# GpSimd start-up order: zero fills of the attention operand buffers, the first layer norm's inverse standard deviation, and the wait ahead of the first weight split

A Trainium2 kernel in raw Bass, reviewed for correctness before it was run.

## The reference

~~~python
import numpy as np
import jax
import jax.numpy as jnp
def _softmax(x, axis=-1):
    return jax.nn.softmax(x, axis=axis)
def _gelu(x):
    return jax.nn.gelu(x, approximate=True)
def _silu(x):
    return jax.nn.silu(x)
def _sigmoid(x):
    return jax.nn.sigmoid(x)
def _layernorm(x, axis=-1, eps=1e-05):
    m = jnp.mean(x, axis=axis, keepdims=True)
    v = jnp.var(x, axis=axis, keepdims=True)
    return (x - m) / jnp.sqrt(v + eps)
def _scatter_add(tgt, idx, src, axis=0):
    return tgt.at[idx].add(src)
def _segment_sum(src, seg, n):
    return jax.ops.segment_sum(src, seg, n)
kernel_name = 'mk_decoder_preln_d1_seqx_r8_6e1b73'
def setup_inputs(seed: int=0):
    np.random.seed(seed)
    _w = jnp.asarray
    def _rec_inputs():
        import jax
        import jax.numpy as jnp
        _rk = jax.random.key(seed)
        x = -0.0003929 + 0.9999 * jax.random.normal(jax.random.fold_in(_rk, 1), (8, 128, 512), jnp.float32)
        _lenS = 128 - jax.random.randint(jax.random.fold_in(_rk, 7), (8,), 0, max(1, 128 // 4) + 1, jnp.int32)
        _lenS2 = 128 - jax.random.randint(jax.random.fold_in(_rk, 8), (8,), 0, max(1, 128 // 4) + 1, jnp.int32)
        _ctx_4096P = jax.random.normal(jax.random.fold_in(_rk, 11), (8, 16, 512), jnp.float32)
        _ctx_4096c = jax.random.dirichlet(jax.random.fold_in(_rk, 511), 0.3 * jnp.ones((16,), jnp.float32), (8, 128))
        _ctx_4096t = jnp.einsum('bsk,bkd->bsd', _ctx_4096c, _ctx_4096P)
        _ctx_4096t = _ctx_4096t * jax.lax.rsqrt(jnp.mean(jnp.square(_ctx_4096t)) + 1e-12) * 0.953939
        ctx_4096 = 2.81802e-05 + 1.00001 * (_ctx_4096t + 0.3 * jax.random.normal(jax.random.fold_in(_rk, 611), (8, 128, 512), jnp.float32))
        itok_BxS2_0_2047 = jax.random.randint(jax.random.fold_in(_rk, 12), (8, 128), 0, 256, jnp.int32)
        return (x, ctx_4096, itok_BxS2_0_2047)
    x, ctx_4096, itok_BxS2_0_2047 = _rec_inputs()
    def _L0_attn_setup():
        import jax, jax.numpy as jnp
        import numpy as np
        D_MODEL, N_HEADS, LATENT, ROPE = (512, 128, 64, 64)
        HEAD_DIM = D_MODEL // N_HEADS
        B, S = (2, 128)
        key = jax.random.key(seed)
        ks = jax.random.split(key, 9)
        def w(k, i, o):
            return jax.random.normal(k, (i, o), dtype=jnp.float32) * (1.0 / np.sqrt(i))
        return {'x': jax.random.normal(ks[0], (B, S, D_MODEL), dtype=jnp.float32), 'Wq_down': w(ks[1], D_MODEL, LATENT), 'Wq_up': w(ks[2], LATENT, N_HEADS * HEAD_DIM), 'Wq_rope': w(ks[3], D_MODEL, N_HEADS * ROPE), 'Wkv_down': w(ks[4], D_MODEL, LATENT), 'Wk_up': w(ks[5], LATENT, N_HEADS * HEAD_DIM), 'Wv_up': w(ks[6], LATENT, N_HEADS * HEAD_DIM), 'Wk_rope': w(ks[7], D_MODEL, ROPE), 'Wo': w(ks[8], N_HEADS * HEAD_DIM, D_MODEL)}
    _L0_attn_all = _L0_attn_setup()
    _L0_attn_in = {k: v for k, v in _L0_attn_all.items() if k in ('Wq_down', 'Wq_up', 'Wq_rope', 'Wkv_down', 'Wk_up', 'Wv_up', 'Wk_rope', 'Wo')}
    del _L0_attn_all
    def _L0_xattn_setup():
        import jax, jax.numpy as jnp
        import numpy as np
        HIDDEN = 512
        N_HEADS = 32
        N_KV_HEADS = 8
        HEAD_DIM = HIDDEN // N_HEADS
        N_REP = N_HEADS // N_KV_HEADS
        ROPE_THETA = 10000.0
        B, S = (2, 256)
        def _rotate_half(x):
            x1, x2 = jnp.split(x, 2, axis=-1)
            return jnp.concatenate((-x2, x1), axis=-1)
        def _rope_cos_sin(position_ids):
            inv_freq = 1.0 / ROPE_THETA ** (jnp.arange(0, HEAD_DIM, 2, dtype=jnp.float32) / HEAD_DIM)
            freqs = position_ids[..., None].astype(jnp.float32) * inv_freq
            emb = jnp.concatenate((freqs, freqs), axis=-1)
            return (jnp.cos(emb)[:, None, :, :], jnp.sin(emb)[:, None, :, :])
        key = jax.random.key(seed)
        ks = jax.random.split(key, 9)
        sc = 1.0 / np.sqrt(HIDDEN)
        query = jax.random.normal(ks[0], (B, S, HIDDEN), jnp.float32)
        key_t = jax.random.normal(ks[1], (B, S, HIDDEN), jnp.float32)
        value = jax.random.normal(ks[2], (B, S, HIDDEN), jnp.float32)
        position_ids = jnp.sort(jax.random.randint(ks[3], (B, S), 0, S), axis=-1)
        Wq = jax.random.normal(ks[4], (HIDDEN, N_HEADS * HEAD_DIM), jnp.float32) * sc
        Wk = jax.random.normal(ks[5], (HIDDEN, N_KV_HEADS * HEAD_DIM), jnp.float32) * sc
        Wv = jax.random.normal(ks[6], (HIDDEN, N_KV_HEADS * HEAD_DIM), jnp.float32) * sc
        Wo = jax.random.normal(ks[7], (N_HEADS * HEAD_DIM, HIDDEN), jnp.float32) * sc
        return {'query': query, 'key': key_t, 'value': value, 'position_ids': position_ids, 'Wq': Wq, 'Wk': Wk, 'Wv': Wv, 'Wo': Wo}
    _L0_xattn_all = _L0_xattn_setup()
    _L0_xattn_in = {k: v for k, v in _L0_xattn_all.items() if k in ('Wq', 'Wk', 'Wv', 'Wo')}
    del _L0_xattn_all
    def _L0_ffn_setup():
        import jax, jax.numpy as jnp
        import numpy as np
        B, S, D_IN, D_OUT = (2, 256, 512, 512)
        E, K, R = (8, 2, 16)
        SCALING = 32.0 / 16.0
        key = jax.random.key(seed)
        ks = jax.random.split(key, 6)
        x = jax.random.normal(ks[0], (B, S, D_IN), dtype=jnp.float32)
        gate_w = jax.random.normal(ks[1], (E, D_IN), dtype=jnp.float32) * 0.02
        base_w = jax.random.normal(ks[2], (D_OUT, D_IN), dtype=jnp.float32) * 0.02
        base_b = jax.random.normal(ks[3], (D_OUT,), dtype=jnp.float32) * 0.02
        lora_A = jax.random.normal(ks[4], (E, R, D_IN), dtype=jnp.float32) * 0.02
        lora_B = jax.random.normal(ks[5], (E, D_OUT, R), dtype=jnp.float32) * 0.02
        return {'x': x, 'gate_w': gate_w, 'base_w': base_w, 'base_b': base_b, 'lora_A': lora_A, 'lora_B': lora_B}
    _L0_ffn_all = _L0_ffn_setup()
    _L0_ffn_in = {k: v for k, v in _L0_ffn_all.items() if k in ('gate_w', 'base_w', 'base_b', 'lora_A', 'lora_B')}
    del _L0_ffn_all
    return {'x': x, 'ctx_4096': ctx_4096, 'itok_BxS2_0_2047': itok_BxS2_0_2047, 'L0_attn_Wq_down': _L0_attn_in['Wq_down'], 'L0_attn_Wq_up': _L0_attn_in['Wq_up'], 'L0_attn_Wq_rope': _L0_attn_in['Wq_rope'], 'L0_attn_Wkv_down': _L0_attn_in['Wkv_down'], 'L0_attn_Wk_up': _L0_attn_in['Wk_up'], 'L0_attn_Wv_up': _L0_attn_in['Wv_up'], 'L0_attn_Wk_rope': _L0_attn_in['Wk_rope'], 'L0_attn_Wo': _L0_attn_in['Wo'], 'L0_xattn_Wq': _L0_xattn_in['Wq'], 'L0_xattn_Wk': _L0_xattn_in['Wk'], 'L0_xattn_Wv': _L0_xattn_in['Wv'], 'L0_xattn_Wo': _L0_xattn_in['Wo'], 'L0_ffn_gate_w': _L0_ffn_in['gate_w'], 'L0_ffn_base_w': _L0_ffn_in['base_w'], 'L0_ffn_base_b': _L0_ffn_in['base_b'], 'L0_ffn_lora_A': _L0_ffn_in['lora_A'], 'L0_ffn_lora_B': _L0_ffn_in['lora_B']}
def reference(x, ctx_4096, itok_BxS2_0_2047, L0_attn_Wq_down, L0_attn_Wq_up, L0_attn_Wq_rope, L0_attn_Wkv_down, L0_attn_Wk_up, L0_attn_Wv_up, L0_attn_Wk_rope, L0_attn_Wo, L0_xattn_Wq, L0_xattn_Wk, L0_xattn_Wv, L0_xattn_Wo, L0_ffn_gate_w, L0_ffn_base_w, L0_ffn_base_b, L0_ffn_lora_A, L0_ffn_lora_B):
    import jax
    import jax.numpy as jnp
    def _L0_attn_ref(x, Wq_down, Wq_up, Wq_rope, Wkv_down, Wk_up, Wv_up, Wk_rope, Wo):
        import jax, jax.numpy as jnp
        import numpy as np
        D_MODEL, N_HEADS, LATENT, ROPE = (512, 128, 64, 64)
        HEAD_DIM = D_MODEL // N_HEADS
        B, S = (2, 128)
        b, s, _ = x.shape
        c_q = x @ Wq_down
        c_kv = x @ Wkv_down
        q_c = (c_q @ Wq_up).reshape(b, s, N_HEADS, HEAD_DIM)
        q_r = (x @ Wq_rope).reshape(b, s, N_HEADS, ROPE)
        k_c = (c_kv @ Wk_up).reshape(b, s, N_HEADS, HEAD_DIM)
        v_c = (c_kv @ Wv_up).reshape(b, s, N_HEADS, HEAD_DIM)
        k_r = x @ Wk_rope
        scale = jnp.asarray((HEAD_DIM + ROPE) ** 0.5, x.dtype)
        scores = (jnp.einsum('bqhd,bkhd->bhqk', q_c, k_c) + jnp.einsum('bqhd,bkd->bhqk', q_r, k_r)) / scale
        attn = jax.nn.softmax(scores, axis=-1)
        out = jnp.einsum('bhqk,bkhd->bqhd', attn, v_c)
        out = out.reshape(b, s, N_HEADS * HEAD_DIM)
        return out @ Wo
    def _L0_xattn_ref(query, key, value, position_ids, Wq, Wk, Wv, Wo):
        import jax, jax.numpy as jnp
        import numpy as np
        HIDDEN = 512
        N_HEADS = 32
        N_KV_HEADS = 8
        HEAD_DIM = HIDDEN // N_HEADS
        N_REP = N_HEADS // N_KV_HEADS
        ROPE_THETA = 10000.0
        B, S = (2, 256)
        def _rotate_half(x):
            x1, x2 = jnp.split(x, 2, axis=-1)
            return jnp.concatenate((-x2, x1), axis=-1)
        def _rope_cos_sin(position_ids):
            inv_freq = 1.0 / ROPE_THETA ** (jnp.arange(0, HEAD_DIM, 2, dtype=jnp.float32) / HEAD_DIM)
            freqs = position_ids[..., None].astype(jnp.float32) * inv_freq
            emb = jnp.concatenate((freqs, freqs), axis=-1)
            return (jnp.cos(emb)[:, None, :, :], jnp.sin(emb)[:, None, :, :])
        nb, q_len, _ = query.shape
        q = jnp.einsum('bse,ef->bsf', query, Wq).reshape(nb, q_len, N_HEADS, HEAD_DIM).transpose(0, 2, 1, 3)
        k = jnp.einsum('bse,ef->bsf', key, Wk).reshape(nb, q_len, N_KV_HEADS, HEAD_DIM).transpose(0, 2, 1, 3)
        v = jnp.einsum('bse,ef->bsf', value, Wv).reshape(nb, q_len, N_KV_HEADS, HEAD_DIM).transpose(0, 2, 1, 3)
        cos, sin = _rope_cos_sin(position_ids)
        q = q * cos + _rotate_half(q) * sin
        k = k * cos + _rotate_half(k) * sin
        k = jnp.repeat(k, N_REP, axis=1)
        v = jnp.repeat(v, N_REP, axis=1)
        scale = 1.0 / jnp.sqrt(jnp.asarray(HEAD_DIM, q.dtype))
        scores = jnp.einsum('bhqd,bhkd->bhqk', q, k) * scale
        probs = jax.nn.softmax(scores, axis=-1)
        ctx = jnp.einsum('bhqk,bhkd->bhqd', probs, v)
        ctx = ctx.transpose(0, 2, 1, 3).reshape(nb, q_len, N_HEADS * HEAD_DIM)
        return jnp.einsum('bsf,fe->bse', ctx, Wo)
    def _L0_ffn_ref(x, gate_w, base_w, base_b, lora_A, lora_B):
        import jax, jax.numpy as jnp
        import numpy as np
        B, S, D_IN, D_OUT = (2, 256, 512, 512)
        E, K, R = (8, 2, 16)
        SCALING = 32.0 / 16.0
        gate_logits = jnp.einsum('bsd,ed->bse', x, gate_w)
        weights, selected = jax.lax.top_k(gate_logits, K)
        weights = jax.nn.softmax(weights.astype(jnp.float32), axis=2).astype(x.dtype)
        result = jnp.einsum('bsd,od->bso', x, base_w) + base_b
        w_full = jnp.sum(jax.nn.one_hot(selected, E, dtype=x.dtype) * weights[..., None], axis=2)
        low = jnp.einsum('bsd,erd->ebsr', x, lora_A)
        lora_out = jnp.einsum('ebsr,eor,bse->bso', low, lora_B, w_full)
        result = result + SCALING * lora_out
        return result
    x = x + _L0_attn_ref(_layernorm(x, axis=-1), L0_attn_Wq_down, L0_attn_Wq_up, L0_attn_Wq_rope, L0_attn_Wkv_down, L0_attn_Wk_up, L0_attn_Wv_up, L0_attn_Wk_rope, L0_attn_Wo)
    x = x + _L0_xattn_ref(_layernorm(x, axis=-1), ctx_4096, ctx_4096, itok_BxS2_0_2047, L0_xattn_Wq, L0_xattn_Wk, L0_xattn_Wv, L0_xattn_Wo)
    x = x + _L0_ffn_ref(_layernorm(x, axis=-1), L0_ffn_gate_w, L0_ffn_base_w, L0_ffn_base_b, L0_ffn_lora_A, L0_ffn_lora_B)
    return x
_drawn_inputs = setup_inputs
def setup_inputs(seed=0):
    import zlib
    import numpy as np
    out = dict(_drawn_inputs(seed))
    spreads = {}
    factors = {'L0_ffn_base_b': 3.738}
    for name, (base, spread) in spreads.items():
        noise = np.random.default_rng([zlib.crc32(name.encode()), seed]).standard_normal(out[name].shape)
        drawn = base * np.exp(spread * noise) if base else spread * noise
        out[name] = jnp.asarray(drawn.astype(out[name].dtype))
    for name, factor in factors.items():
        out[name] = (out[name] * factor).astype(out[name].dtype)
    return out
~~~

## The kernel before

This version passed the check below.

Parts that the change does not touch are left out, as marked.

~~~python
import math
from contextlib import ExitStack
import concourse.bass as bass
from concourse import mybir
F32 = mybir.dt.float32
F16 = mybir.dt.float16
I32 = mybir.dt.int32
ALU = mybir.AluOpType
ACT = mybir.ActivationFunctionType
AX = mybir.AxisListType
P = 128
B, S, DM = 8, 128, 512
TOK = B * S
KT = DM // P
HALF = TOK // 2
EPS = 1e-5
WS = 256.0
H, HD, RD, LAT = 128, 4, 64, 64
GH = 4
NG = H // GH
HT = H // KT
GW = GH * RD
CR = 3 * HD
CROW = RD
MROW = RD + GH * CR
MS = 16.0
ATT_SCALE = float(HD + RD) ** -0.5
VC = HD + 1
XH, NKV, XD_, THETA = 32, 8, 16, 10000.0
REP = XH // NKV
HF = XD_ // 2
XT_H = P // XD_
XS = float(XD_) ** -0.5
XVC = XD_ + 1
KW = NKV * XD_
XROW = P // 2
X3 = 3 * XD_
UQ, UC = XT_H // 2, XT_H // 2 + XT_H // REP
NU = B * KT
TWO_PI = (6.28125, 0.0019340515136718750, 1.2556659146e-06)
MAGIC = 1.5 * 2 ** 23
E, R, SCALING = 8, 16, 2.0
AG = E * R + E
def build(nc, x, ctxT, pos, wdkr, wup, wqr, wo, xwq, xwkv, xwo, bw, ag, lb, bb, out):
    es = ExitStack()
    with es:
        def sem(name):
            return es.enter_context(nc.semaphore(name))
# ... lines 49 to 60 left out
        mv = sb("mv", [P, 3, B, 2])
        rstd = sb("rstd", [P, 3, B])
        power = sb("power", [P, 1])
        wscale = sb("wscale", [P, 1, 1])
        wo_sb = sb("wo_sb", [P, KT, DM])
# ... lines 66 to 89 left out
        QC = sb("QC", [P, 2, 2, GH, HALF], F16)
        t2_at = top[0]
        QS = sb("QS", [P, 2, 2, GH, HALF], F16)
        KC = sb("KC", [P, 2, TOK], F16)
        KS = sb("KS", [P, TOK], F16)
        pr_at = top[0]
        PR = sb("PR", [P, B, GH * S])
        v_at = top[0]
        V = sb("V", [P, B, H, VC])
        Vg = sb("Vg", [P, 2, B, 32])
        os_at = top[0]
        OS = sb("OS", [P, 2, GH * S])
# ... lines 102 to 118 left out
        CS = sb("CS", [P, 2, TOK], F16)
        assert top[0] <= os_at + 2 * GH * S * 4
        top[0] = end1 - 4 * KT * TOK * 2
        U = sb("U", [P, KT, TOK])
        SU = sb("SU", [P, KT, TOK])
# ... lines 124 to 152 left out
        KQ = sb("KQ", [P, 2, UC, S], F16)
        xvz = sb("xvz", [P, B, NKV, 32])
        xm = sb("xm", [P, 4, REP])
        XP = sb("XP", [P, 4, REP, S])
        XPT = sb("XPT", [P, 4, REP, S])
        OW = sb("OW", [P, 2 * S])
        rz = sb("rz", [P, XT_H])
        O2 = sb("O2", [P, 2, DM])
        O2h = sb("O2h", [P, 2, KT, S], F16)
        O2l = sb("O2l", [P, 2, KT, S], F16)
        ex = sb("ex", [P, E])
        mx = sb("mx", [P, 1])
        gt = sb("gt", [P, E, E])
        eq = sb("eq", [P, E, E])
        rank = sb("rank", [P, E])
        low = sb("low", [P, 2, AG])
        lowT = sb("lowT", [P, 2, S])
        assert top[0] <= end1 - 4 * KT * TOK * 2
        PS = es.enter_context(nc.psum_tensor("PS", [P, 8, 512], F32))
        PT16 = PS[:, 0, :].bitcast(F16)
        YD = nc.dram_tensor("q_content_parts", [H, CR, TOK], F16, kind="Internal").ap()
        XD = nc.dram_tensor("k_content_parts", [H, CR, TOK], F16, kind="Internal").ap()
        OD = nc.dram_tensor("head_outputs", [NG, GH * VC, GH, B, S], F32, kind="Internal").ap()
        s_x = [sem(f"x_in{b}") for b in range(B)]
        s_wd, s_up, s_wo = sem("wd_in"), sem("up_in"), sem("wo_in")
        s_zero, s_id = sem("zeroed"), sem("ident_ready")
        s_con = sem("constants")
        s_dch, s_pch = sem("dve_chain"), sem("pool_chain")
        s_wdh, s_wds = sem("wd_high"), sem("wd_split")
        s_c, s_ce, s_cl, s_kc = sem("c_ready"), sem("c_high"), sem("c_low"), sem("k_copied")
        s_u, s_uh, s_ul, s_uv = sem("up_ready"), sem("up_high"), sem("up_low"), sem("v_out")
        s_yx = [sem("content_stored0"), sem("content_stored1")]
        s_w = [sem("w_in0"), sem("w_in1")]
        s_ws = sem("w_split")
        s_vg = sem("vg_ready")
        s_q, s_qh, s_ql = sem("q_ready"), sem("q_high"), sem("q_low")
        s_y = [sem("y_in0"), sem("y_in1")]
        s_a, s_m, s_mt, s_me = sem("a_ready"), sem("max_ready"), sem("mT_ready"), sem("mT_out")
        s_md = [sem("m_in0"), sem("m_in1")]
        s_qd = [sem("qs_in0"), sem("qs_in1")]
        s_b, s_e, s_pv, s_oe = sem("b_ready"), sem("exp_ready"), sem("pv_ready"), sem("o_out")
        s_od = [sem("o_stored0"), sem("o_stored1")]
        s_ud = [sem(f"u_in{T}") for T in range(KT)]
        s_un, s_o1, s_x1 = sem("u_norm"), sem("o1_ready"), sem("x1_ready")
        s_out = sem("stored")
        s_wx, s_ctx, s_pos, s_ffn = sem("xw_in"), [sem(f"ctx_in{k}") for k in range(KT)], sem("pos_in"), sem("ffn_in")
        s_red, s_sc = sem("angles_ready"), sem("sincos_ready")
        s_kw, s_kvh, s_kvl = sem("kvw_in"), sem("ctx_high"), sem("ctx_low")
        s_kv, s_kvo, s_kvr, s_kx = sem("kv_ready"), sem("kv_out"), sem("k_roped"), sem("k_spread")
        s_xh, s_xl = sem("weights_high"), sem("weights_low")
        n_var = [sem(f"var_ready{n}") for n in range(3)]
        n_sd = [sem(f"rstd_ready{n}") for n in range(3)]
        n_xn = [sem(f"normed{n}") for n in range(3)]
        n_tp = [sem(f"normed_turned{n}") for n in range(3)]
        n_th = [sem(f"normed_high{n}") for n in range(3)]
        n_tl = [sem(f"normed_low{n}") for n in range(3)]
        s_xq, s_xqp, s_xqr = sem("xq_ready"), sem("xq_read"), sem("xq_roped")
        s_xvz, s_ow, s_bk = sem("xv_zeros"), sem("xo_copied"), sem("xo_turned")
        s_xqa, s_qst, s_kst = sem("xq_added"), sem("xq_high"), sem("xk_parts")
        s_xt, s_kq = sem("kq_turned"), sem("kq_out")
        s_s, s_xm, s_ex, s_pt = sem("xs_ready"), sem("xmax_ready"), sem("xexp_ready"), sem("pT_ready")
        s_pe = [sem("pT_out0"), sem("pT_out1")]
        s_xo, s_xon = sem("xo_ready"), sem("xo_out")
        s_ot, s_oT, s_oTl, s_o2, s_x2 = sem("oT_ready"), sem("oT_high"), sem("oT_low"), sem("o2_ready"), sem("x2_ready")
        s_xb, s_lg, s_ge = sem("bias_added"), sem("low_ready"), sem("low_out")
        s_gx, s_gy = sem("gate_ready"), sem("gate_exp")
        s_lw, s_lt, s_lT, s_f, s_x3 = sem("low_weighted"), sem("lowT_ready"), sem("lowT_out"), sem("ffn_ready"), sem("x3_ready")
        bF = (6, 7)
        EARLY = 6
        FIRST, LAST = -2 * KT, (B + 3) * KT - 3
        bQ, bA, bB, bM, bO = (0, 1), (2, 3), (4, 5), 6, 7
        def base_bank(v):
            return bF[1] if v < B - 2 else 2 + v % 2
        bT = (0, 1, 6, 7)
        block = es.enter_context(nc.Block())
        def latents(CS, KS):
            return [(CS[:, w], 2 + t, RD * w, t) for w in range(2) for t in range(2)] + \
                [(KS, 4 + t, RD * t, t) for t in range(2)]
        def steps(eng, step, first, last, before, after):
            for g in before:
                step(g, g % 2)
            with eng.Fori(0, (last - first + 1) // 2) as i:
                step(2 * i + first, 1)
                step(2 * i + first + 1, 0)
            for g in after:
                step(g, g % 2)
        @block.sync
        def _(sp):
            for b in range(B):
                sp.dma_start(xs[:, b, :], x[b]).then_inc(s_x[b], 16)
            sp.dma_start(wd_raw[:], wdkr).then_inc(s_wd, 16)
            sp.dma_start(posi[:], pos).then_inc(s_pos, 16)
            sp.dma_start(kvw_raw[:], xwkv).then_inc(s_kw, 16)
            for k in range(KT):
                sp.dma_start(ctx_raw[:, k], ctxT[:, k]).then_inc(s_ctx[k], 16)
            sp.dma_start(up[:], wup).then_inc(s_up, 16)
            for g in range(2):
                sp.dma_start(Wraw[:, g], wqr[g]).then_inc(s_w[g], 16)
            sp.dma_start(wo_sb[:], wo).then_inc(s_wo, 16)
            sp.dma_start(wx_raw[:], xwq).then_inc(s_wx, 16)
            for t, d in ((xwo_sb, xwo), (bw_raw, bw), (ag_raw, ag)):
                sp.dma_start(t[:], d).then_inc(s_ffn, 16)
            def store(T):
                sp.wait_ge(s_uh, 4 * (T + 1))
                sp.wait_ge(s_ul, 4 * (T + 1))
                for p, (q, k) in enumerate([(0, 2), (0, 3), (1, 2)]):
                    for D, w in ((YD, q), (XD, k)):
                        sp.dma_start(D[HT * T:HT * (T + 1), HD * p:HD * (p + 1), :],
                                     stg[:, w, T, :]).then_inc(s_yx[T > 0], 16)
            def contents(g, par):
                for j in range(GH):
                    r = CROW + CR * j
                    sp.dma_start(QC[r:r + CR, par, :, j, :], YD[bass.ds(g * GH + j, 1)].rearrange("h r k -> (h r) k")
                                 ).then_inc(s_y[par], 16)
                sp.dma_start(KC[CROW:MROW, par, :], XD[bass.ds(g * GH, GH)].rearrange("h r k -> (h r) k")
                             ).then_inc(s_y[par], 16)
            def q_again(g, par, t):
                sp.wait_ge(s_qh, 8 * g + 4 * (t + 1))
                sp.dma_start(QS[RD:P, par, t], QC[0:RD, par, t]).then_inc(s_qd[t], 16)
            def maxima(g, par, t):
                sp.wait_ge(s_me, 2 * g + t + 1)
                sp.dma_start(QC[MROW:MROW + 1, par, t], mT[:, t, :]).then_inc(s_md[t], 16)
            def outputs(g, t):
                sp.wait_ge(s_oe, 2 * g + t + 1)
                for b in range(4):
                    sp.dma_start(OD[bass.ds(g, 1), :, :, 4 * t + b, :].rearrange("a r j q -> (a r) j q"),
                                 OS[32 * b:32 * b + GH * VC, t, :]).then_inc(s_od[t], 16)
            def step(g, par):
                cur, nxt = not isinstance(g, int) or g >= 0, not isinstance(g, int) or g + 1 < NG
                if cur:
                    q_again(g, par, 1)
                if nxt:
                    if not isinstance(g, int) or g >= 1:
                        sp.wait_ge(s_b, 8 * g)
                    contents(g + 1, 1 - par)
                if not isinstance(g, int) or g >= 1:
                    outputs(g - 1, 1)
                if not isinstance(g, int) or g + 3 < NG:
                    sp.wait_ge(s_ws, g + 2)
                    sp.dma_start(Wraw[:, 1 - par], wqr[bass.ds(g + 3, 1)].rearrange("a p k n -> (a p) k n")
                                 ).then_inc(s_w[1 - par], 16)
                if cur:
                    maxima(g, par, 1)
                if nxt:
                    q_again(g + 1, 1 - par, 0)
                if cur:
                    outputs(g, 0)
                if nxt:
                    maxima(g + 1, 1 - par, 0)
            def gather(T):
                for t in range(2):
                    sp.wait_ge(s_od[t], 64 * (T + 1) * NG // KT)
                src = OD[T * NG // KT:(T + 1) * NG // KT].rearrange("g r j b q -> g r j (b q)")
                for j in range(GH):
                    rows = slice(j * P // GH, (j + 1) * P // GH)
                    sums = src[:, VC * j + HD:VC * (j + 1), j, :].to_broadcast([NG // KT, HD, TOK])
                    sp.dma_start(U[rows, T, :], src[:, VC * j:VC * j + HD, j, :]).then_inc(s_ud[T], 16)
                    sp.dma_start(SU[rows, T, :], sums).then_inc(s_ud[T], 16)
            store(0)
            store(1)
            sp.wait_ge(s_yx[0], 16 * 6)
            sp.wait_ge(s_zero, 3)
            contents(0, 0)
            sp.wait_ge(s_ws, 1)
            sp.dma_start(Wraw[:, 0], wqr[2]).then_inc(s_w[0], 16)
            store(2)
            store(3)
            sp.wait_ge(s_kc, 2)
            q_again(0, 0, 0)
            maxima(0, 0, 0)
            sp.wait_ge(s_yx[1], 16 * 6 * (KT - 1))
            steps(sp, step, 1, 24, [0], [])
            for g in range(25, NG):
                step(g, g % 2)
                if g - 25 < KT - 1:
                    gather(g - 25)
            outputs(NG - 1, 1)
            gather(KT - 1)
            sp.wait_ge(s_q, 4 * NG)
            sp.dma_start(lb_sb[:], lb).then_inc(s_ffn, 16)
            sp.dma_start(bias[:], bb.to_broadcast([P, DM])).then_inc(s_ffn, 16)
            for b in range(B):
                sp.wait_ge(s_x3, b + 1)
                sp.dma_start(out[b], xs[:, b, :]).then_inc(s_out, 16)
            sp.wait_ge(s_out, 16 * B)
        @block.gpsimd
        def _(pool):
            nc.gpsimd.memset(ident[:], 0.0).then_inc(s_pch, 1)
            pool.wait_ge(s_pch, 1)
            nc.gpsimd.affine_select(out=ident[:], in_=ident[:], compare_op=ALU.not_equal, fill=1.0,
                                    base=0, pattern=[[-1, P]], channel_multiplier=1).then_inc(s_id, 1)
            nc.gpsimd.memset(power[:], -0.5)
            nc.gpsimd.memset(xv[:, :, :, XD_], 1.0)
            nc.gpsimd.memset(wscale[:], WS)
            for i in range(HF):
                nc.gpsimd.memset(invf[:, i:i + 1], 1.0 / THETA ** (2 * i / XD_))
            nc.gpsimd.memset(before[:], 1.0).then_inc(s_con, 1)
            pool.wait_ge(s_con, 1)
            nc.gpsimd.affine_select(out=before[:], in_=before[:], compare_op=ALU.is_gt, fill=0.0, base=0,
                                    pattern=[[1, E], [-1, E]], channel_multiplier=0).then_inc(s_con, 1)
            pool.wait_ge(n_var[0], 1)
            nc.gpsimd.tensor_tensor(rstd[:, 0], rstd[:, 0], power[:].to_broadcast([P, B]), ALU.pow).then_inc(n_sd[0], 1)
            pool.wait_ge(n_sd[0], 1)
            nc.gpsimd.memset(QC[RD:P], 0.0).then_inc(s_zero, 1)
            pool.wait_ge(s_zero, 1)
            nc.gpsimd.memset(KC[96:P], MS).then_inc(s_zero, 1)
            pool.wait_ge(s_zero, 2)
            nc.gpsimd.memset(Vg[:], 0.0).then_inc(s_zero, 1)
            pool.wait_ge(s_zero, 3)
            def split(g, par):
                if not isinstance(g, int) or g >= 2:
                    pool.wait_ge(s_q, 4 * (g - 1))
                pool.wait_ge(s_w[par], 8 * (g - par) + 16)
                scale = wscale[:].to_broadcast([P, KT, GW])
                nc.gpsimd.tensor_tensor(Wh[:, par], Wraw[:, par], scale, ALU.mult).then_inc(s_pch, 1)
                pool.wait_ge(s_pch, 2 * g + 2)
                nc.gpsimd.tensor_tensor(Wraw[:, par], Wraw[:, par], scale, ALU.mult).then_inc(s_pch, 1)
                pool.wait_ge(s_pch, 2 * g + 3)
                nc.gpsimd.tensor_tensor(Wl[:, par], Wraw[:, par], Wh[:, par], ALU.subtract).then_inc(s_ws, 1)
            def values(g, par):
                if not isinstance(g, int) or g >= 2:
                    pool.wait_ge(s_pv, 2 * (g - 1))
                nc.gpsimd.tensor_copy(
                    Vg[:, par, :, 0:GH * VC],
                    V[:].rearrange("p b h c -> p b (h c)")[:, :, bass.ds(g * (GH * VC), GH * VC)]).then_inc(s_vg, 1)
            split(0, 0)
            split(1, 1)
            pool.wait_ge(s_ce, 6)
            for i in range(2):
                nc.gpsimd.tensor_copy(KC[0:RD, i, :], KS[0:RD, :]).then_inc(s_kc, 1)
            pool.wait_ge(s_kv, B)
            nc.gpsimd.memset(V[:, :, :, HD], 1.0).then_inc(s_zero, 1)
            pool.wait_ge(s_uv, B)
            pool.wait_ge(s_zero, 4)
            values(0, 0)
            def step(g, par):
                if not isinstance(g, int) or g + 2 < NG:
                    split(g + 2, par)
                if not isinstance(g, int) or g + 1 < NG:
                    values(g + 1, 1 - par)
            steps(pool, step, 1, 28, [0], [29, 30])
            pool.wait_ge(s_pv, 2 * NG)
            nc.gpsimd.tensor_copy(id16[:], ident[:])
            nc.gpsimd.memset(kst[:], 0.0)
            nc.gpsimd.memset(xvz[:], 0.0).then_inc(s_xvz, 1)
            nc.gpsimd.memset(qst[:], 0.0).then_inc(s_kx, 1)
            pool.wait_ge(s_xvz, 1)
            nc.gpsimd.tensor_copy(xvz[:, :, :, 0:XVC], xv[:]).then_inc(s_xvz, 1)
            pool.wait_ge(s_kx, 1)
            def inverse(n, b):
                if 0 <= b < B:
                    pool.wait_ge(n_var[n], b + 1)
                    nc.gpsimd.tensor_tensor(rstd[:, n, b:b + 1], rstd[:, n, b:b + 1], power[:], ALU.pow).then_inc(n_sd[n], 1)
            pool.wait_ge(s_ffn, 80)
            for u in range(FIRST, LAST):
                b, r = (u + 1) // KT, (u + 1) % KT
                if r == 0 and 0 <= b - 2 < B:
                    v = b - 2
                    pool.wait_ge(n_xn[2], v + 1)
                    nc.gpsimd.tensor_tensor(xs[:, v, :], xs[:, v, :], bias[:], ALU.add).then_inc(s_xb, 1)
                if r == 1 and 0 <= b + 1 < B:
                    v = b + 1
                    pool.wait_ge(s_xqp, v + 1)
                    if v >= 2:
                        pool.wait_ge(s_xt, KT * (v - 1))
                    q, t = (w.rearrange("p (h d) -> p h d", d=XD_) for w in (qr[:], rt[:, 0]))
                    part = [qst[:, v % 2, :, XD_ * i:XD_ * (i + 1)] for i in range(3)]
                    t1 = rt[:, 1].rearrange("p (h d) -> p h d", d=XD_)
                    nc.gpsimd.tensor_tensor(part[0], t, t1, ALU.add).then_inc(s_qst, 1)
                    nc.gpsimd.tensor_tensor(part[1], t, t1, ALU.add)
                    pool.wait_ge(s_qst, v + 1)
                    pool.wait_ge(s_xqa, v + 1)
                    nc.gpsimd.tensor_tensor(part[2], q, part[0], ALU.subtract).then_inc(s_xqr, 1)
                if r == 2:
                    inverse(1, b + 2)
                if r == 2 and 0 <= b + 2 < B:
                    v = b + 2
                    if v >= 2:
                        pool.wait_ge(s_xt, KT * (v - 1))
                    k = krc[:, v, :, None, :].to_broadcast([P, NKV, 2, XD_])
                    part = [kst[:, v % 2, :, :, XD_ * i:XD_ * (i + 1)] for i in range(3)]
                    nc.gpsimd.tensor_copy(part[0], k).then_inc(s_kst, 1)
                    nc.gpsimd.tensor_copy(part[2], k)
                    pool.wait_ge(s_kst, 2 * v + 1)
                    nc.gpsimd.tensor_tensor(part[1], k, part[0], ALU.subtract).then_inc(s_kst, 1)
                if r == 3:
                    inverse(2, b - 1)
        @block.scalar
        def _(act):
            act.wait_ge(s_wd, 16)
            nc.scalar.activation(wd_h[:], wd_raw[:], ACT.Copy, scale=WS).then_inc(s_wdh, 1)
            act.wait_ge(s_kw, 16)
            nc.scalar.activation(kvw_h[:], kvw_raw[:], ACT.Copy, scale=WS).then_inc(s_kvh, 1)
            for b in range(B):
                act.wait_ge(n_tp[0], b + 1)
                nc.scalar.activation(XTh[:, :, b * S:(b + 1) * S],
                                     PS[:, bT[b % 4], :].rearrange("p (k s) -> p k s", k=KT), ACT.Copy).then_inc(n_th[0], 1)
            for k in range(KT):
                act.wait_ge(s_ctx[k], 16)
                nc.scalar.activation(CTh[:, k], ctx_raw[:, k], ACT.Copy).then_inc(s_kvh, 1)
            act.wait_ge(s_up, 16)
            nc.scalar.activation(up_h[:], up[:], ACT.Copy, scale=WS).then_inc(s_wdh, 1)
            for n, (to, bank, r, t) in enumerate(latents(CS, KS)):
                act.wait_ge(s_c, (1, 2, 2, 2, 3, 4)[n])
                nc.scalar.activation(to[0:RD, t * HALF:(t + 1) * HALF], PS[r:r + RD, bank, :], ACT.Copy,
                                     scale=1 / WS).then_inc(s_ce, 1)
            act.wait_ge(s_con, 2)
            for b in range(B):
                if b == B // 2:
                    act.wait_ge(s_red, 1)
                    nc.scalar.activation(sincos[:].rearrange("p a b f -> p (a b f)"), red[:].rearrange("p a b f -> p (a b f)"),
                                         ACT.Sin).then_inc(s_sc, 1)
                act.wait_ge(s_kv, b + 1)
                kv = PS[:, bT[b % 4], :].rearrange("p (a h d) -> p a h d", h=NKV, d=XD_)
                nc.scalar.activation(krc[:, b], kv[:, 0], ACT.Copy, scale=1 / WS)
                nc.scalar.activation(xv[:, b, :, 0:XD_], kv[:, 1], ACT.Copy, scale=1 / WS).then_inc(s_kvo, 1)
            for u in range(16):
                act.wait_ge(s_u, u + 1)
                T, w, t = u // 4, u // 2 % 2, u % 2
                nc.scalar.activation(stg[:, 2 * w, T, t * HALF:(t + 1) * HALF], PS[:, bT[u % 4], :],
                                     ACT.Copy, scale=1 / WS).then_inc(s_uh, 1)
            act.wait_ge(s_zero, 4)
            for b in range(B):
                act.wait_ge(s_u, 17 + b)
                nc.scalar.activation(V[:, b, :, 0:HD], PS[:, bT[b % 4], :].rearrange("p (h d) -> p h d", d=HD),
                                     ACT.Copy, scale=1 / WS).then_inc(s_uv, 1)
            act.wait_ge(s_kvr, B)
            def q_high(g, par, c):
                t, p = c // 2, c % 2
                act.wait_ge(s_q, 4 * g + c + 1)
                for h in range(2):
                    nc.scalar.activation(QC[0:RD, par, t, 2 * p + h, :],
                                         PS[RD * h:RD * (h + 1), bQ[c % 2], :], ACT.Copy, scale=1 / WS).then_inc(s_qh, 1)
            def exps(g, b):
                act.wait_ge(s_b, 8 * g + b + 1)
                if not isinstance(g, int) or g >= 1:
                    act.wait_ge(s_pv, 2 * g - 1 + b // 4)
                nc.scalar.activation(PR[:, b, :], PS[:, bB[b % 2], :], ACT.Exp, scale=ATT_SCALE).then_inc(s_e, 1)
            def o_out(g, t):
                act.wait_ge(s_pv, 2 * g + t + 1)
                if not isinstance(g, int) or g >= 1:
                    act.wait_ge(s_od[t], 64 * g)
                nc.scalar.activation(OS[:, t, :], PS[:, bO, :], ACT.Copy).then_inc(s_oe, 1)
            def step(g, par):
                cur, nxt = not isinstance(g, int) or g >= 0, not isinstance(g, int) or g + 1 < NG
                if not isinstance(g, int) or g >= 1:
                    o_out(g - 1, 1)
                if nxt:
                    if not isinstance(g, int) or g >= 1:
                        act.wait_ge(s_b, 8 * g)
                    q_high(g + 1, 1 - par, 0)
                if cur:
                    for b in range(4):
                        exps(g, b)
                if nxt:
                    q_high(g + 1, 1 - par, 1)
                if cur:
                    o_out(g, 0)
                    exps(g, 4)
                    exps(g, 5)
                if nxt:
                    q_high(g + 1, 1 - par, 2)
                if cur:
                    exps(g, 6)
                    exps(g, 7)
                if nxt:
                    q_high(g + 1, 1 - par, 3)
            steps(act, step, 1, 30, [-1, 0], [31])
            o_out(NG - 1, 1)
            act.wait_ge(s_wx, 16)
            act.wait_ge(s_ffn, 48)
            act.wait_ge(s_b, 8 * NG)
            for h, w in ((Wxh, wx_raw), (woh, xwo_sb), (bwh, bw_raw), (agh, ag_raw)):
                nc.scalar.activation(h[:], w[:], ACT.Copy, scale=WS).then_inc(s_xh, 1)
            def norm_high(n, b, bank, used):
                if 0 <= b < B:
                    act.wait_ge(n_tp[n], b + 1)
                    if b >= 2:
                        act.wait_ge(used, b - 1)
                    nc.scalar.activation(Ah[:, n, b % 2], PS[:, bank, :].rearrange("p (k s) -> p k s", k=KT),
                                         ACT.Copy).then_inc(n_th[n], 1)
            def probs_out(u, h):
                act.wait_ge(s_pt, 2 * u + h + 1)
                if u >= 2:
                    act.wait_ge(s_xo, u - 1)
                nc.scalar.activation(XPT[:, (2 * u + h) % 4].rearrange("p j q -> p (j q)"), PS[:, 4 + h, :],
                                     ACT.Copy).then_inc(s_pe[h], 1)
            def exp_half(n):
                act.wait_ge(s_xm, n + 1)
                if n >= 4:
                    act.wait_ge(s_pt, n - 3)
                for j in range(REP):
                    last = nc.scalar.activation(XP[:, n % 4, j], PS[:, 2 + n % 2, j * S:(j + 1) * S], ACT.Exp,
                                                bias=xm[:, n % 4, j:j + 1])
                last.then_inc(s_ex, 1)
            def turned_out(u):
                if 0 <= u + 2 < NU:
                    v = u + 2
                    act.wait_ge(s_xt, v + 1)
                    if v >= 2:
                        act.wait_ge(s_s, 2 * (v - 1))
                    nc.scalar.activation(KQ[:, v % 2].rearrange("p c s -> p (c s)"), PT16[:, 0:UC * S], ACT.Copy).then_inc(s_kq, 1)
            for u in range(FIRST, LAST):
                b, r = (u + 1) // KT, (u + 1) % KT
                turned_out(u)
                if r == 1 and 0 <= b - 3 < B:
                    v = b - 3
                    act.wait_ge(s_lt, v + 1)
                    if v >= 2:
                        act.wait_ge(s_f, v - 1)
# ... lines 563 to 597 left out
        def _(dve):
# ... lines 599 to 609 left out
            link(last)
            nc.vector.tensor_scalar(rstd[:, 0], mv[:, 0, :, 1], EPS, None, ALU.add).then_inc(n_var[0], 1)
            dve.wait_ge(n_sd[0], 1)
            for b in range(B):
                nc.vector.tensor_scalar(xn[:, b, :], xs[:, b, :], mv[:, 0, b, 0:1], rstd[:, 0, b:b + 1],
                                        ALU.subtract, ALU.mult).then_inc(n_xn[0], 1)
            dve.wait_ge(s_wdh, 1)
            nc.vector.scalar_tensor_tensor(wd_l[:], wd_raw[:], WS, wd_h[:], ALU.mult, ALU.subtract).then_inc(s_wds, 1)
# ... lines 618 to 631 left out
            link(nc.vector.tensor_copy(posf[:], posi[:]))
            link(nc.vector.tensor_tensor(ang[:], posf[:, :, None].to_broadcast([P, B, HF]),
                                         invf[:, None, :].to_broadcast([P, B, HF]), ALU.mult))
            for i, quarter in enumerate((0.0, 0.25)):
                r = red[:, i]
# ... lines 637 to 648 left out
            def rope(q, t, nh, b, co, si):
                q = q.rearrange("p (h a f) -> p h a f", a=2, f=HF)
                t = [t[:, i, :].rearrange("p (h a f) -> p h a f", a=2, f=HF) for i in range(2)]
                nc.vector.tensor_tensor(t[0], q, co[:, b, None, None, :].to_broadcast([P, nh, 2, HF]), ALU.mult)
                nc.vector.tensor_tensor(t[1][:, :, 0, :], q[:, :, 1, :], si[:, b, 0, None, :].to_broadcast([P, nh, HF]), ALU.mult)
                return nc.vector.tensor_tensor(t[1][:, :, 1, :], q[:, :, 0, :], si[:, b, 1, None, :].to_broadcast([P, nh, HF]), ALU.mult)
            for n, (to, bank, r, t) in enumerate(latents(CS, KS)):
                dve.wait_ge(s_ce, n + 1)
                sl = slice(t * HALF, (t + 1) * HALF)
                nc.vector.scalar_tensor_tensor(to[RD:P, sl], PS[r:r + RD, bank, :], 1 / WS, to[0:RD, sl],
                                               ALU.mult, ALU.subtract).then_inc(s_cl, 1)
            dve.wait_ge(s_sc, 1)
# ... lines 661 to 677 left out
            def q_low(g, par, c):
                t, p = c // 2, c % 2
                for h in range(2):
                    dve.wait_ge(s_qh, 8 * g + 2 * c + h + 1)
                    j = 2 * p + h
                    nc.vector.scalar_tensor_tensor(QS[0:RD, par, t, j, :], PS[RD * h:RD * (h + 1), bQ[c % 2], :], 1 / WS,
                                                   QC[0:RD, par, t, j, :], ALU.mult, ALU.subtract).then_inc(s_ql, 1)
            def row_max(g, par, b):
                dve.wait_ge(s_a, 8 * g + b + 1)
# ... lines 687 to 737 left out
            def norm_stats(n, b):
                if 0 <= b < B:
                    link(nc.vector.bn_stats(stats[:, n, :], xs[:, b, :]))
                    link(nc.vector.bn_aggr(mv[:, n, b, :], stats[:, n, :]))
                    nc.vector.tensor_scalar(rstd[:, n, b:b + 1], mv[:, n, b, 1:2], EPS, None, ALU.add).then_inc(n_var[n], 1)
            def norm_rows(n, b):
                if 0 <= b < B:
                    dve.wait_ge(n_sd[n], b + 1)
                    if b >= 2:
                        dve.wait_ge(n_tp[n], b - 1)
                    nc.vector.tensor_scalar(pn[:, n, b % 2], xs[:, b, :], mv[:, n, b, 0:1], rstd[:, n, b:b + 1],
                                            ALU.subtract, ALU.mult).then_inc(n_xn[n], 1)
            def norm_low(n, b, bank):
                if 0 <= b < B:
# ... lines 752 to 765 left out
            def x_outputs(u):
# ... lines 767 to 774 left out
                for i in range(2):
                    last = nc.vector.tensor_tensor(to[:, :, i], o[:, i, :, :, 0:XD_],
                                                   by[:, :, i, :, None].to_broadcast([P, 2, 2, XD_]), ALU.mult)
                last.then_inc(s_xon, 1)
                dve.wait_ge(s_xon, u + 1)
            def gate_first(b):
# ... lines 781 to 783 left out
                nc.vector.tensor_scalar(ex[:], lg, mx[:], None, ALU.subtract).then_inc(s_gx, 1)
                one, other = lg[:, :, None].to_broadcast([P, E, E]), lg[:, None, :].to_broadcast([P, E, E])
                nc.vector.tensor_tensor(gt[:], other, one, ALU.is_gt)
                link(nc.vector.tensor_tensor(eq[:], other, one, ALU.is_equal))
# ... lines 788 to 790 left out
            def gate_last(b):
# ... lines 792 to 796 left out
                l = low[:, b % 2, 0:E * R].rearrange("p (e r) -> p e r", r=R)
                nc.vector.tensor_tensor(l, l, ex[:, :, None].to_broadcast([P, E, R]), ALU.mult).then_inc(s_lw, 1)
                dve.wait_ge(s_lw, b + 1)
            def x1(v):
# ... lines 801 to 875 left out
        def _(pe):
# ... lines 877 to 884 left out
            for b in range(B):
                pe.wait_ge(n_xn[0], b + 1)
                if b >= 4:
                    pe.wait_ge(n_tl[0], b - 3)
# ... lines 889 to 900 left out
            for k in range(KT):
                for n, (wt, xt) in enumerate(down):
                    for t in range(2):
                        last = mm(PS[RD * t:RD * (t + 1), 4 + t, :], wt[:, k, 2 * LAT:], xt[:, k, t * HALF:(t + 1) * HALF],
                                  start=(k == 0 and n == 0), stop=(k == KT - 1 and n == 2))
                        if k == KT - 1 and n == 2:
# ... lines 907 to 950 left out
            def rough_scores(g, par, b):
# ... lines 952 to 959 left out
                for j in range(GH):
                    last = mm(PS[:, bA[b % 2], j * S:(j + 1) * S], QC[0:MROW, par, b // 4, j, b % 4 * S:(b % 4 + 1) * S],
                              KC[0:MROW, par, b * S:(b + 1) * S], start=True, stop=True)
                last.then_inc(s_a, 1)
# ... lines 964 to 968 left out
            def scores(g, par, b):
# ... lines 970 to 976 left out
                mm(PS[:, bB[b % 2], :].rearrange("p (j q) -> p j q", j=GH), KC[0:MROW + 1, par, b * S:(b + 1) * S],
                   QC[0:MROW + 1, par, t, :, b % 4 * S:(b % 4 + 1) * S], start=True, stop=False)
                mm(PS[:, bB[b % 2], :].rearrange("p (j q) -> p j q", j=GH), KS[:, b * S:(b + 1) * S],
                   QS[:, par, t, :, b % 4 * S:(b % 4 + 1) * S], start=False, stop=True).then_inc(s_b, 1)
# ... lines 981 to 1096 left out
            def norm_turn(n, b, bank):
                if 0 <= b < B:
                    pe.wait_ge(n_xn[n], b + 1)
                    take(bank, n_tl[n], b + 1)
                    for k in range(KT):
# ... lines 1102 to 1170 left out
def kernel(**inputs):
# ... lines 1172 to 1193 left out
    args = [nc.dram_tensor("in_" + k, v.shape, mybir.dt.from_np(v.dtype), kind="ExternalInput").ap() for k, v in arrays.items()]
    out = nc.dram_tensor("y", (B, S, DM), F32, kind="ExternalOutput").ap()
# ... lines 1196 to 1199 left out
~~~

## The change

GpSimd has nothing to do while the `x` tiles arrive, so the one-time fills of `QC`, `KC` and `Vg` move into that gap, ahead of the wait for the first layer norm's variance. The `QC` fill is issued through an fp32 view, which halves its element count for the same zero bytes. The power op for `rstd` then runs as soon as the variance is ready. The first weight split starts only after VectorE has written all eight normalised tiles, so the split does not compete with them.

~~~diff
--- before.py
+++ after.py
@@ -349,17 +349,17 @@
             nc.gpsimd.memset(before[:], 1.0).then_inc(s_con, 1)
             pool.wait_ge(s_con, 1)
             nc.gpsimd.affine_select(out=before[:], in_=before[:], compare_op=ALU.is_gt, fill=0.0, base=0,
                                     pattern=[[1, E], [-1, E]], channel_multiplier=0).then_inc(s_con, 1)
-            pool.wait_ge(n_var[0], 1)
-            nc.gpsimd.tensor_tensor(rstd[:, 0], rstd[:, 0], power[:].to_broadcast([P, B]), ALU.pow).then_inc(n_sd[0], 1)
-            pool.wait_ge(n_sd[0], 1)
-            nc.gpsimd.memset(QC[RD:P], 0.0).then_inc(s_zero, 1)
+            nc.gpsimd.memset(QC[RD:P].bitcast(F32), 0.0).then_inc(s_zero, 1)
             pool.wait_ge(s_zero, 1)
             nc.gpsimd.memset(KC[96:P], MS).then_inc(s_zero, 1)
             pool.wait_ge(s_zero, 2)
             nc.gpsimd.memset(Vg[:], 0.0).then_inc(s_zero, 1)
             pool.wait_ge(s_zero, 3)
+            pool.wait_ge(n_var[0], 1)
+            nc.gpsimd.tensor_tensor(rstd[:, 0], rstd[:, 0], power[:].to_broadcast([P, B]), ALU.pow).then_inc(n_sd[0], 1)
+            pool.wait_ge(n_xn[0], B)
             def split(g, par):
                 if not isinstance(g, int) or g >= 2:
                     pool.wait_ge(s_q, 4 * (g - 1))
                 pool.wait_ge(s_w[par], 8 * (g - par) + 16)
~~~

## The check

The check is the build for the chip, then a run in the instruction-level simulator with its race detector on. The run must end, and the outputs must be finite and agree with the reference within bounds. The ways it can end:

A. it passes
B. a data race: two accesses to the same memory (SBUF, PSUM or DRAM) that nothing orders, a PSUM bank conflict among them
C. a semaphore race: a wait that different increments can meet, or an increment or clear that is not ordered with a wait and can change what the wait sees
D. deadlock or hang: instructions wait on each other for ever, whether the build finds the cycle, the simulator stops, or the run times out
E. NaN or inf turns up in an output or on the way
F. wrong values: finite, but they differ from the reference by more than the check allows
G. a read of memory that was never written or still holds another tile's data, or an access out of bounds
H. the build refuses the kernel: no space, an operand or instruction that the hardware rules do not allow, or a check of the builder such as low-precision accumulation
I. the chip stops the program with an error

## The review, before the run

**Early fills against other users of the same bytes.** This is the main risk, since buffers are overlaid by address (`t2_at`, `pr_at`, `v_at`, `os_at`). The old code ran the fills after `n_sd[0]`, hence after every `bn_stats` of the first norm. The new code orders them after nothing but Pool's own set-up.
- The input DMAs issued at the start, other than those of `x`, were never ordered against `n_sd[0]`, so an overlap with one of their targets would already have raced before.
- VectorE, ScalarE and PE work after `n_sd[0]` was likewise unordered with the fills, or ordered through `s_zero`, which is unchanged.
- Only data touched before `n_var[0]` can newly collide. That is `xs`, the first norm's statistics, `mv` and `rstd`.
- `xs` survives to the end of the kernel. `mv` and `rstd` are allocated near the top, away from `QC`.
- `QC` lies before `t2_at`. `KC` sits between `QS` and `pr_at`, and `Vg` between `V` and `os_at`.
- The home of the first norm's `bn_stats` output is in omitted lines. It is a few dozen words and is unlikely to lie in `KC` or `Vg`.

**Fills against their consumers.** `sp.wait_ge(s_zero, 3)` still precedes `contents(0, 0)`, which loads rows 64 and up of `QC` and rows 64 to 111 of `KC`. Row 112 of `KC` keeps `MS` from the fill of `KC[96:P]`. Pool waits for `s_zero` 3 before it goes on to `values(0, 0)`. ScalarE writes only `QC[0:RD]`, which the fill does not touch.

**Counts on `s_zero`.** Increments are 1, 2, 3, then 4 from the `V` ones column. The waits for 1, 2, 3 and 4 stand in the same order, and Pool is the only producer.

**`rstd` and `power`.** `pool.wait_ge(n_var[0], 1)` still stands directly before the power op, so VectorE's `rstd[:, 0]` has landed. The fill of `power` precedes the `before` memset, whose `s_con` increment Pool has already waited on. VectorE reads `rstd[:, 0]` after `dve.wait_ge(n_sd[0], 1)`, unchanged.

**The dropped self-wait.** `pool.wait_ge(n_sd[0], 1)` is gone, but `pool.wait_ge(n_xn[0], B)` implies it, because VectorE writes `xn` only after `n_sd[0]`. Later power ops use `rstd[:, 1]` and `rstd[:, 2]`, which are other bytes.

**Deadlock.** The new wait needs eight increments. The loop over `b in range(B)` gives exactly eight, into separate `xn[:, b, :]` slices, with no wait inside the loop. Those ops need only `n_sd[0]`, which Pool issues before it blocks. The fills need only Pool's own semaphores. No cycle forms.

**Semaphore races.** `n_xn[0]` is incremented by VectorE alone; the later norms use `n_xn[1]` and `n_xn[2]`. The `s_pch` values that `split` expects (2g+2 and 2g+3) still start from the single `ident` increment.

**Split buffers.** `split(0, 0)` and `split(1, 1)` now start behind a stronger wait. No ordering on `Wh`, `Wl` or `Wraw` is lost.

**The fp32 view.** `QC` holds 2·2·4·512 fp16 per partition, which is 16384 bytes or 4096 fp32 words. The innermost run of 512 fp16 becomes 256 fp32 at unit step, and the pattern keeps one partition dimension and four free ones, as before. The Trainium skill's SBUF page requires a start at a multiple of the element size. The large buffers have sizes that are multiples of four, so the base should be aligned. Zero has the same bytes in both dtypes. The kernel already uses `bitcast` to narrow on `PS`; widening is the untried direction.

**Numerics.** No computed value changes.

The place that deserves the least trust is `QC[RD:P].bitcast(F32)`, followed by the hidden location of the first norm's statistics.

Chances: A 0.89, B 0.04, C 0.01, D 0.01, E 0.005, F 0.01, G 0.01, H 0.02, I 0.005.

Forecast: A.

## The result

The version failed with a data race.

~~~text
RaceCondition: Serialization hazard (Pool instruction with Q7 core 4 writing SBUF partitions 64-79 then Pool instruction with Q7 core 0 writing SBUF partitions 64-79): the earlier instruction is Pool instruction #20 and engine Pool is only synchronized with Pool instructions through #19 when the current instruction issues; two Q7 cores both reading, or both writing, the same 16 SBUF partitions at the same time can corrupt data and hang the Pool engine (seen on trn2 hardware). Make the Pool engine wait for the earlier instruction's completion before it issues the current one.
Earlier instruction:
I-714 :  PL TensorScalarAffineSelect wait:S[constants]>=1 out=[dt.float32@before_74_set:[[64, 128], [1, 64]]] in=[R[Pool_zero], dt.float32@before_74_set:[[64, 128], [1, 64]]] base=0 pattern=[[1, 8], [-1, 8]] channel_multiplier=0 compare_op=AluOpType.is_gt fill_value=nan  update:S[constants]++1
Current instruction:
I-715 :  PL Memset out=[dt.float32@QC_80_set+262144:[[4096, 64], [1, 4096]]] mode=Const constant=0  update:S[zeroed]++1
~~~

## The repair

A later version passed the same check. Against the failing version:

~~~diff
--- before.py
+++ after.py
@@ -344,18 +344,19 @@
             nc.gpsimd.memset(power[:], -0.5)
             nc.gpsimd.memset(xv[:, :, :, XD_], 1.0)
             nc.gpsimd.memset(wscale[:], WS)
             for i in range(HF):
                 nc.gpsimd.memset(invf[:, i:i + 1], 1.0 / THETA ** (2 * i / XD_))
             nc.gpsimd.memset(before[:], 1.0).then_inc(s_con, 1)
             pool.wait_ge(s_con, 1)
             nc.gpsimd.affine_select(out=before[:], in_=before[:], compare_op=ALU.is_gt, fill=0.0, base=0,
                                     pattern=[[1, E], [-1, E]], channel_multiplier=0).then_inc(s_con, 1)
+            pool.wait_ge(s_con, 2)
             nc.gpsimd.memset(QC[RD:P].bitcast(F32), 0.0).then_inc(s_zero, 1)
             pool.wait_ge(s_zero, 1)
             nc.gpsimd.memset(KC[96:P], MS).then_inc(s_zero, 1)
             pool.wait_ge(s_zero, 2)
             nc.gpsimd.memset(Vg[:], 0.0).then_inc(s_zero, 1)
             pool.wait_ge(s_zero, 3)
             pool.wait_ge(n_var[0], 1)
             nc.gpsimd.tensor_tensor(rstd[:, 0], rstd[:, 0], power[:].to_broadcast([P, B]), ALU.pow).then_inc(n_sd[0], 1)
             pool.wait_ge(n_xn[0], B)
~~~

## Why

**The lines.** The failing pair is the second `nc.gpsimd.affine_select(out=before[:], ...)` and the fill placed straight after it, `nc.gpsimd.memset(QC[RD:P].bitcast(F32), 0.0).then_inc(s_zero, 1)`. They share no byte: one writes `before`, the other `QC`. The tool objects to the partitions, not to the addresses.

**How the message comes about.**
- The `affine_select` covers 128 partitions from partition 0, so Q7 core 4 writes partitions 64-79.
- The fill starts at `RD` = 64 and covers 64 partitions. The printed pattern agrees: offset 262144 is 64 × 4096, with 64 rows. The message gives partitions 64-79 of it to Q7 core 0, so the share of a core is evidently counted from the start partition of the instruction.
- Two different cores therefore write the same 16 partitions, and core 0 may begin the fill while core 4 is still on the earlier instruction.
- The last wait on Pool's own work before the fill is `pool.wait_ge(s_con, 1)`, which the memset of `before` satisfies. That is the "through #19" of the message. The `affine_select` right after it, #20, raises `s_con` to 2, and Pool does not wait for that.

**Why the version before passed.** There the power op and `pool.wait_ge(n_sd[0], 1)` stood between the two. The power op covers 128 partitions from 0, so each core keeps its own partitions and no wait is needed after the `affine_select`. Each core works in order, so completion of the power op on all cores also means that the `affine_select` is done. The change moved the fill in front of that wait and put nothing in its place.

The other fills kept their guards: `pool.wait_ge(s_zero, 1)` before `KC[96:P]`, which starts at 96, and `pool.wait_ge(s_zero, 2)` before `Vg`, which starts at 0.

**The repair.** Its one line, `pool.wait_ge(s_con, 2)`, holds the fill until the `affine_select` has completed. In the code shown Pool alone raises `s_con`, and its second increment, which brings the count to 2, is that instruction's. This is a cure: it adds the order that the message asks for.

The early fills, the fp32 view, the later power op, the missing `pool.wait_ge(n_sd[0], 1)` and the new `pool.wait_ge(n_xn[0], B)` all stay in the version that passed. None of them is a fault for this check in itself; what the failing version lacks is a wait between the `affine_select` and the first fill.

**Not settled.** The fill without the fp32 view, at the new place, is not run. The pattern of partitions would be the same, so the same report is to be expected. Whether the early fills save any time is also not shown.

## On a chip

Harm on a chip is likely enough to treat as real: the message says that two cores writing the same 16 partitions at once "can corrupt data and hang the Pool engine (seen on trn2 hardware)". The Trainium skill's GPSIMD page supports the missing order, since consecutive Pool instructions are no barrier between the cores, but it assigns fixed partitions to each core and describes stale reads, so the shift of cores with the start partition and the write-write harm rest on the message alone. No chip run is shown.

## The review in hindsight

The step that went wrong is "The new code orders them after nothing but Pool's own set-up." It took program order on Pool for a real order and then, in that section, looked only for other engines and overlaid bytes. Pool against Pool was examined elsewhere for shared data (`power`, `rstd`), but not for the first fill against the `affine_select`.

The section "The dropped self-wait" asked only whether `rstd` was still safe. It did not ask what else `pool.wait_ge(n_sd[0], 1)` had separated: work on all 128 partitions from a fill that starts at partition 64.

The code gave a hint. `pool.wait_ge(s_zero, 1)` and `pool.wait_ge(s_zero, 2)` stand between fills of different buffers, so no data dependency explains them; each stands where the start partition changes (64, 96, 0). The fill of `QC` had such a wait before the change, and after it the nearest one is `pool.wait_ge(s_con, 1)`, one instruction too early. The GPSIMD page's warning that consecutive Pool instructions are no barrier between cores should have prompted that question, although the page does not state the shift of cores with the start partition.

The counts on `s_zero`, the deadlock argument and the 4096-word arithmetic for the fp32 view were right. The place named as least trusted contains the right instruction, but for its dtype view, which the later passing version keeps.

## What to carry to other kernels

When a GpSimd instruction is moved, compare its start partition with that of the Pool instructions in front of it that have not been waited for. If the start changes and the two both read, or both write, some of the same 16 partitions, put a wait of Pool for the last of them or an explicit drain in between, even where the two touch different buffers. Check the Pool instructions behind it in the same way; an equal start does not replace a wait that the data needs. A wait of an engine on its own semaphore that no data dependency explains may be guarding this, so before moving code out from behind it, find the wait that takes its place and check which instruction its count stands for.
